# A change to a kernel

A Trainium2 kernel in Tile for eight cores. Each change is traced through the code before it is run; then its result is given, and at the end why.

## The inputs

From the reference program:

~~~python
kernel_name = 'mk_decoder_preln_d1_seqx_r4_133749'
~~~

The reference program's inputs, by name, type and shape, before any split over the cores:

~~~text
x: bfloat16 [8, 256, 512]
ctx_2048: bfloat16 [8, 256, 512]
L0_attn_Wq: bfloat16 [512, 2048]
L0_attn_Wk: bfloat16 [512, 512]
L0_attn_Wv: bfloat16 [512, 512]
L0_attn_Wo: bfloat16 [2048, 512]
L0_attn_bo: bfloat16 [512]
L0_xattn_ssm_kernel: bfloat16 [32, 512]
L0_xattn_D: bfloat16 [32]
L0_ffn_w_gate_up: bfloat16 [4096, 512]
L0_ffn_w_proj: bfloat16 [512, 2048]
~~~

## The kernel

This version passes the check below.

~~~python
import ml_dtypes
import numpy as np
import concourse.bass as bass
import concourse.tile as tile
from concourse import libnrt, mybir
from concourse.kernels.custom_comms.mesh import tile_mesh_allgather_device
F32 = mybir.dt.float32
BF = mybir.dt.bfloat16
I16 = mybir.dt.int16
ALU = mybir.AluOpType
ACTF = mybir.ActivationFunctionType
GROUPS = [list(range(8))]
NTZ = 4
LIMIT = 1e19
def input_shard_spec():
    eight = ("core_a", "core_b", "hbm")
    return {
        "x": (eight, None, None),
        "ctx_2048": (eight, None, None),
        "L0_ffn_w_gate_up": (eight, None),
        "L0_ffn_w_proj": (None, eight),
    }
def _consts():
    bf = ml_dtypes.bfloat16
    d = np.arange(128) % 64
    inv = 1.0 / 10000.0 ** ((d // 2 * 2) / 64.0)
    ang = inv[:, None] * np.arange(256)[None, :]
    cs = np.stack([np.cos(ang), np.cos(ang), np.sin(ang), np.sin(ang)], 1)
    rot = np.zeros((128, 128), np.float32)
    for i in range(64):
        rot[2 * i + 1, 2 * i] = -1.0
        rot[2 * i, 2 * i + 1] = 1.0
    ident = np.eye(128, dtype=np.float32)
    pw_ = np.zeros((128, 128), np.float32)
    for i in range(128):
        pw_[i, i % 64 * 2 + i // 64] = 1.0
    mats = np.concatenate([rot, ident, pw_], 1).astype(bf)
    slope = 2.0 ** (-(np.arange(1, 33) * 8.0 / 32))
    pos = np.arange(256.0)
    def split(v):
        hi = v.astype(np.float32).astype(bf)
        lo = (v - hi.astype(np.float64)).astype(np.float32).astype(bf)
        return hi, lo
    qa = np.zeros((4, 32, 256), bf)
    ka = np.zeros((4, 8, 256), bf)
    sh, sl = split(slope)
    bh, bl = split(-slope[:, None] * pos[None, :])
    qa[0], qa[1] = sh[:, None], sl[:, None]
    qa[2], qa[3] = bh, bl
    ka[0] = ka[1] = pos.astype(bf)[None, :]
    ka[2] = ka[3] = np.ones(256, bf)
    return cs.astype(bf), mats, qa, ka
class Buf:
    def __init__(self, pool, shape, dt, name, tag=None, bufs=1):
        self.args = (pool, shape, dt, name)
        self.tag, self.bufs = (id(pool), tag or name), bufs
        self.users, self.tile = [], None
    def __getitem__(self, k):
        if self.tile is None:
            pool, shape, dt, name = self.args
            self.tile = pool.tile(shape, dt, name=name, tag=self.tag[1], bufs=self.bufs)
        return self.tile[k]
class Order:
    def __init__(self):
        self.ops = []
        self.writers, self.readers = {}, {}
        self.pri = 0
        self.drain = None
    def __call__(self, eng, cost, fn, r=(), w=(), pri=None, lat=0.2):
        deps = set()
        k = len(self.ops)
        for x in r:
            deps.update(self.writers.get(x, ()))
            self.readers.setdefault(x, []).append(k)
        for x in w:
            deps.update(self.writers.get(x, ()))
            deps.update(self.readers.get(x, ()))
        for x in w:
            self.writers[x] = [k]
            self.readers[x] = []
        deps.discard(k)
        bufs = [x for x in dict.fromkeys((*r, *w)) if isinstance(x, Buf)]
        for x in bufs:
            x.users.append(k)
        self.ops.append((eng, cost, fn, deps, bufs, (self.pri if self.drain is None else min(self.pri, self.drain)) if pri is None else pri, lat))
    def order(self):
        n = len(self.ops)
        end, start = [None] * n, [None] * n
        free = {}
        held, left = {}, {}
        for o in self.ops:
            for b in o[4]:
                left[b] = len(b.users)
        todo = sorted(range(n), key=lambda k: (self.ops[k][5], k))
        now, seq = 0.0, []
        freed = {}
        while todo:
            moved, nxt = False, float("inf")
            busy = set()
            for k in todo:
                eng, cost, fn, deps, bufs, pri, lat = self.ops[k]
                if eng in busy:
                    continue
                engs = eng if isinstance(eng, tuple) else (eng,)
                t = free.get(eng, 0.0)
                ok = True
                for d in deps:
                    if end[d] is None:
                        ok = False
                        break
                    e2 = self.ops[d][0]
                    t = max(t, end[d] + (self.ops[d][6] if e2 != eng else (0.0 if eng in ("PE", "DMA") else 0.07)))
                if not ok:
                    continue
                need = [b for b in bufs if left[b] == len(b.users)]
                for b in need:
                    a = held.setdefault(b.tag, [])
                    if len(a) >= b.bufs:
                        o = a[-b.bufs]
                        if left[o]:
                            ok = False
                            break
                        t = max(t, freed[o])
                if not ok:
                    continue
                if t > now + 1e-9:
                    nxt = min(nxt, t)
                    continue
                for b in need:
                    held[b.tag].append(b)
                start[k], end[k] = t, now + cost
                for e in engs:
                    free[e] = max(now, free.get(e, 0.0)) + cost
                for b in bufs:
                    left[b] -= 1
                    if not left[b]:
                        freed[b] = max(end[u] for u in b.users)
                seq.append(k)
                todo.remove(k)
                moved = True
                break
            if not moved:
                assert nxt < float("inf"), ("no operation can start", now, [(k, self.ops[k][0], self.ops[k][5], self.ops[k][4] and self.ops[k][4][-1].args[3]) for k in todo[:12]])
                now = nxt
        self.end = end
        return seq
def kernel(tc: tile.TileContext, ins: dict, outs: list) -> None:
    nc = tc.nc
    cs_np, mats_np, qa_np, ka_np = _consts()
    cs_d = nc.inline_tensor(cs_np, name="c_cs")
    mats_d = nc.inline_tensor(mats_np, name="c_mats")
    qa_d = nc.inline_tensor(qa_np, name="c_qa")
    ka_d = nc.inline_tensor(ka_np, name="c_ka")
    x, ctx = ins["x"], ins["ctx_2048"]
    Wq, Wk, Wv, Wo, bo = (ins["L0_attn_" + n] for n in ("Wq", "Wk", "Wv", "Wo", "bo"))
    ker, Dv = ins["L0_xattn_ssm_kernel"], ins["L0_xattn_D"]
    wgu, wpr = ins["L0_ffn_w_gate_up"], ins["L0_ffn_w_proj"]
    out = outs[0]
    V, S, G, T, Y = nc.vector, nc.scalar, nc.gpsimd, nc.tensor, nc.sync
    kpad_d = nc.dram_tensor("kpad", [32, 640], BF)
    with (
        tc.sbuf_pool(name="st", bufs=1) as P1,
        tc.sbuf_pool(name="tmp", bufs=2) as P2,
        tc.psum_pool(name="ps", bufs=1) as PS,
        tc.manual_schedule(),
    ):
        op = Order()
        def t1(shape, dt, name, tag=None):
            return Buf(P1, shape, dt, name, tag, 1)
        def t2(shape, dt, name, tag=None, bufs=2):
            return Buf(P2, shape, dt, name, tag, bufs)
        def bank(shape, dt, name, tag):
            return Buf(PS, shape, dt, name, tag, {"cx": 2, "ps": 3}.get(tag, 1))
        def pe(n, fn, r, w):
            op("PE", n * 0.52e-3, fn, r, w)
        def load(dst, ap, src, nbytes, key=None, eng=Y, r=()):
            op("DMA", nbytes / 330e3, lambda: eng.dma_start(out=ap(), in_=src()), r, [dst] if key is None else [key, *([dst] if isinstance(dst, Buf) else [])], lat=1.6)
        K1 = 1024
        xs = t1([128, 2, 512], BF, "xs")
        gun = t1([128, 4, 512], BF, "gun", "f2")
        mats = t1([128, 384], BF, "mats")
        wk = t1([128, 4, 512], BF, "wk", "f0")
        wpn = t1([128, 4, 256], BF, "wpn", "h0")
        cs = t1([128, 4, 256], BF, "cs", "h3")
        wq = [t1([128, 4, 512], BF, f"wq{c}", f"w{c}") for c in range(4)]
        qr = t1([68, 32, 256], BF, "qr", "big1")
        kr = t1([68, 8, 256], BF, "kr")
        kp = t1([32, 640], BF, "kp")
        dsb = t1([32, 1], BF, "dsb")
        wv = t1([128, 4, 512], BF, "wv", "f1")
        cxn = t1([128, 2, 512], BF, "cxn", "h1")
        bob = t1([1, 512], BF, "bob")
        wqv = Wq.rearrange("(b p) c -> p b c", p=128)
        def gload(dst, ap, src, key):
            op("POOL", 0.5, lambda: G.dma_start(out=ap(), in_=src()), (), [key], lat=2.5)
        for b in range(2):
            load(xs, (lambda b: lambda: xs[:, b])(b), (lambda b: lambda: x[0, b * 128:(b + 1) * 128])(b), 128 * K1, key=("xs", b))
        XS = [("xs", 0), ("xs", 1)]
        load(mats, lambda: mats[:], lambda: mats_d[:, :], 96 * K1)
        load(wk, lambda: wk[:], lambda: Wk.rearrange("(b p) c -> p b c", p=128), 512 * K1)
        load(gun, lambda: gun[:], lambda: wgu.rearrange("(b p) d -> p b d", p=128), 512 * K1)
        load(cs, lambda: cs[:], lambda: cs_d[:, :, :], 256 * K1)
        def loadq(c):
            load(wq[c], lambda: wq[c][:], lambda: wqv[:, :, c * 512:(c + 1) * 512], 512 * K1)
        loadq(0)
        load(wv, lambda: wv[:], lambda: Wv.rearrange("(b p) c -> p b c", p=128), 512 * K1)
        load(wpn, lambda: wpn[:], lambda: wpr.rearrange("(b p) h -> p b h", p=128), 256 * K1)
        loadq(1)
        load(cxn, lambda: cxn[:], lambda: ctx[0].rearrange("(b p) d -> p b d", p=128), 256 * K1)
        loadq(2)
        loadq(3)
        gload(kp, lambda: kp[:, 128:640], lambda: ker[:, :], kp)
        gload(dsb, lambda: dsb[:], lambda: Dv.rearrange("(p o) -> p o", o=1), dsb)
        gload(qr, lambda: qr[64:68], lambda: qa_d[:, :, :], "qa")
        gload(kr, lambda: kr[64:68], lambda: ka_d[:, :, :], "ka")
        gload(bob, lambda: bob[:], lambda: bo.rearrange("(o c) -> o c", o=1), bob)
        def rot():
            return mats[:, 0:128]
        def idb():
            return mats[:, 128:256]
        def pwt():
            return mats[:, 256:384]
        neg30 = t1([128, 1], F32, "neg30")
        mhalf = t1([128, 1], F32, "mhalf")
        o2048 = t1([128, 1], BF, "o2048")
        v1 = t1([128, 2, 8, 65], BF, "v1")
        ones1 = t1([1, 128], BF, "ones1")
        warm = t1([128, 512], BF, "warm", "h2")
        op("DVE", 0.3, lambda: V.memset(warm[:], 0.0), (), [warm])
        op("DVE", 0.05, lambda: V.memset(neg30[:], -30.0), (), [neg30])
        op("DVE", 0.05, lambda: V.memset(mhalf[:], -0.5), (), [mhalf])
        op("DVE", 0.05, lambda: V.memset(o2048[:], 1.0 / 2048), (), [o2048])
        op("POOL", 0.1, lambda: G.memset(v1[:, :, :, 64:65], 1.0), (), ["v1o"])
        op("POOL", 0.1, lambda: G.memset(ones1[:], 1.0), (), [ones1])
        op("POOL", 0.1, lambda: G.memset(kp[:, 0:128], 0.0), (), ["kpz"])
        pw = bank([128, 512], F32, "pw", "cv")
        def warmup():
            for k in range(13):
                T.matmul(out=pw[:], lhsT=warm[:, 0:128], rhs=warm[:], start=True, stop=True)
        op("PE", 5.2, warmup, [warm], [pw])
        def layernorm(src, dst, rk, wk_, psum=False, flat=None):
            bs = t2([128, 6], F32, "bs")
            mv = t2([128, 2], F32, "mv")
            ve = t2([128, 1], F32, "ve")
            rs = t2([128, 1], F32, "rs")
            op("DVE", 0.6, lambda: V.bn_stats(out=bs[:], in_=(flat or src)()), rk, [bs])
            op("DVE", 0.08, lambda: V.bn_aggr(out=mv[:], in_=bs[:]), [bs], [mv])
            op("DVE", 0.07, lambda: V.tensor_scalar(out=ve[:], in0=mv[:, 1:2], scalar1=1e-5, scalar2=None, op0=ALU.add), [mv], [ve])
            op("POOL", 0.51, lambda: G.tensor_tensor(out=rs[:], in0=ve[:], in1=mhalf[:, 0:1], op=ALU.pow), [ve, mhalf], [rs])
            op("DVE", 0.72 if psum else 0.33, lambda: V.tensor_scalar(out=dst(), in0=src(), scalar1=mv[:, 0:1], scalar2=rs[:], op0=ALU.subtract, op1=ALU.mult), [*rk, mv, rs], wk_)
        op.pri = 0
        xnT = t1([128, 4, 256], BF, "xnT")
        def ln1(b):
            xn = t2([128, 512], BF, "xn")
            layernorm(lambda: xs[:, b], lambda: xn[:], [("xs", b)], [xn])
            pt = bank([128, 4, 128], BF, "pt", "cx")
            def tr():
                for d in range(4):
                    T.transpose(out=pt[:, d], in_=xn[:, d * 128:(d + 1) * 128], identity=idb())
            pe(512, tr, [xn, mats], [pt])
            op("DVE", 0.33, lambda: V.tensor_copy(out=xnT[:, :, b * 128:(b + 1) * 128], in_=pt[:]), [pt], [("xnT", b)])
        ln1(0)
        ln1(1)
        XN = [("xnT", 0), ("xnT", 1)]
        def rope(ps, dst, key, fast=False):
            qb = t2([128, 2, 256], BF, "qb", bufs=3)
            pr = bank([128, 2, 256], F32, "pr", "pr")
            ta = t2([128, 2, 256], BF, "ta", bufs=3)
            tb = t2([128, 2, 256], BF, "tb")
            op.drain = 9
            op("ACT", 0.48, lambda: S.copy(out=qb[:], in_=ps[:]), [ps], [qb])
            pe(512, lambda: T.matmul(out=pr[:], lhsT=rot(), rhs=qb[:], start=True, stop=True), [qb, mats], [pr])
            if fast:
                op("DVE", 0.335, lambda: V.tensor_tensor(out=ta[:], in0=qb[:], in1=cs[:, 0:2], op=ALU.mult), [qb, cs], [ta])
            else:
                op("POOL", 1.11, lambda: G.tensor_tensor(out=ta[:], in0=qb[:], in1=cs[:, 0:2], op=ALU.mult), [qb, cs], [ta])
            op("DVE", 0.6, lambda: V.tensor_tensor(out=tb[:], in0=pr[:], in1=cs[:, 2:4], op=ALU.mult), [pr, cs], [tb])
            op("DVE", 0.335, lambda: V.tensor_tensor(out=dst(0), in0=ta[0:64], in1=tb[0:64], op=ALU.add), [ta, tb], [(key, 0)])
            op("DVE", 0.335, lambda: V.tensor_tensor(out=dst(1), in0=ta[64:128], in1=tb[64:128], op=ALU.add), [ta, tb], [(key, 1)])
            op.drain = None
        def proj(name, lhs, keys, tag="pq"):
            pk = bank([128, 2, 256], F32, name, tag)
            def mm():
                for j in range(2):
                    for d in range(4):
                        T.matmul(out=pk[:, j], lhsT=lhs(j, d), rhs=xnT[:, d], start=(d == 0), stop=(d == 3))
            pe(2048, mm, keys + XN, [pk])
            return pk
        def kproj(half):
            pk = proj("pk", lambda j, d: wk[:, d, (half * 2 + j) * 128:(half * 2 + j + 1) * 128], [wk], ("pq", "cv")[half])
            rope(pk, lambda t: kr[0:64].rearrange("p (b t) s -> p t b s", t=2)[:, t, half * 2:half * 2 + 2], f"kr{half}", True)
        def qproj(g):
            pq = proj("pq", lambda j, d: wq[g // 2][:, d, (g * 2 + j) % 4 * 128:((g * 2 + j) % 4 + 1) * 128], [wq[g // 2]])
            rope(pq, lambda t: qr[0:64].rearrange("p (b t) s -> p t b s", t=2)[:, t, g * 2:g * 2 + 2], f"qr{g}", g < 2)
        def vproj(b):
            pv = bank([128, 8, 64], F32, "pv", "ps")
            def mm():
                for d in range(4):
                    T.matmul(out=pv[:], lhsT=xnT[:, d, b * 128:(b + 1) * 128], rhs=wv[:, d], start=(d == 0), stop=(d == 3))
            pe(2048, mm, [wv, *XN], [pv])
            op("ACT", 0.48, lambda: S.copy(out=v1[:, b, :, 0:64], in_=pv[:]), [pv], [("v1", b)])
        ctxT = t1([128, 16, 2, 128], BF, "ctxT")
        rden = t1([128, 2, 32], F32, "rden")
        def probs(g, sb, tb, s_, pair):
            ps = bank([128, 4, 128], F32, "ps", "ps")
            kk = [(f"kr{g // 4}", 0), (f"kr{g // 4}", 1), (f"qr{g}", 0), (f"qr{g}", 1), "qa", "ka"]
            pe(512, lambda: T.matmul(out=ps[:], lhsT=kr[:, g, tb * 128:(tb + 1) * 128], rhs=qr[:, 4 * g:4 * g + 4, s_], start=True, stop=True), kk, [ps])
            op.drain = 9
            op("ACT", 0.48, lambda: S.activation(out=ps[:], in_=ps[:], func=ACTF.Tanh, scale=1.0 / 240), [ps], [ps])
            op("ACT", 0.57, lambda: S.activation(out=pair[:, tb], in_=ps[:], func=ACTF.Exp, scale=30.0, bias=neg30[:]), [ps, neg30, pair], [("pT", g, sb, tb)])
            if tb == sb:
                op("POOL", 0.58, lambda: G.affine_select(out=pair[:, tb], in_=pair[:, tb], pattern=[[0, 4], [1, 128]], compare_op=ALU.is_ge, fill=0.0, base=0, channel_multiplier=-1), [pair, ("pT", g, sb, tb)], [("pT", g, sb, tb)])
            op.drain = None
            return ("pT", g, sb, tb)
        def attn(g, sb):
            nt = sb + 1
            s_ = slice(sb * 128, sb * 128 + 128)
            pc = bank([128, 4, 65], F32, "pc", "cx")
            cn = t2([128, 256], BF, "cn", bufs=2)
            px = bank([128, 2, 128], BF, "px", "cx")
            pTs = [None] * nt
            pair = t2([128, nt, 4, 128], BF, f"pT{sb}", bufs=2)
            for tb in range(nt - 1, -1, -1):
                pTs[tb] = probs(g, sb, tb, s_, pair)
            op.drain = 9
            def mm():
                for h in range(4):
                    for tb in range(nt):
                        T.matmul(out=pc[:, h], lhsT=pair[:, tb, h], rhs=v1[:, tb, g], start=(tb == 0), stop=(tb == nt - 1))
            pe(80 * 4 * nt, mm, ["v1o", pair, *pTs, *[("v1", b) for b in range(nt)]], [pc])
            rk = ("rd", g, sb)
            op("DVE", 0.1, lambda: V.reciprocal(out=rden[:, sb, 4 * g:4 * g + 4], in_=pc[:, :, 64]), [pc], [rk])
            op("DVE", 0.335, lambda: V.tensor_tensor(
                out=cn[:].rearrange("p (h e) -> p h e", h=4), in0=pc[:, :, 0:64],
                in1=rden[:, sb, 4 * g:4 * g + 4].unsqueeze(2).to_broadcast([128, 4, 64]), op=ALU.mult), [pc, rk], [cn])
            def tr():
                for j in range(2):
                    T.transpose(out=px[:, j], in_=cn[:, j * 128:(j + 1) * 128], identity=idb())
            op.drain = 8
            pe(256, tr, [cn, mats], [px])
            if sb:
                op("DVE", 0.2, lambda: V.tensor_copy(out=ctxT[:, 2 * g:2 * g + 2, sb], in_=px[:]), [px], [("ctxT", g, sb)])
            else:
                op("ACT", 0.26, lambda: S.copy(out=ctxT[:, 2 * g:2 * g + 2, sb], in_=px[:]), [px], [("ctxT", g, sb)])
            op.drain = None
        onesb = t1([128, 1], F32, "onesb")
        op("POOL", 0.1, lambda: G.memset(onesb[:], 1.0), (), [onesb])
        ENG4 = (mybir.EngineType.SP, mybir.EngineType.PE, mybir.EngineType.Activation, mybir.EngineType.DVE, mybir.EngineType.Pool)
        def guard(sb, po, redo):
            big = t2([128, 1], F32, "big")
            bad = t2([128, 1], F32, "bad")
            flag = t1([1, 1], mybir.dt.int32, f"flag{sb}")
            pfl = bank([128, 512], F32, "pfl", "cx")
            RD = [("rd", g, sb) for g in range(8)]
            op("DVE", 0.1, lambda: V.reduce_max(out=big[:], in_=rden[:, sb], axis=mybir.AxisListType.X), RD, [big])
            op("DVE", 0.07, lambda: V.tensor_scalar(out=bad[:], in0=big[:], scalar1=LIMIT, scalar2=None, op0=ALU.is_gt), [big], [bad])
            op("PE", 0.1, lambda: T.matmul(out=pfl[0:1, 0:1], lhsT=bad[:], rhs=onesb[:], start=True, stop=True), [bad, onesb], [pfl])
            op("DVE", 0.07, lambda: V.tensor_copy(out=flag[:], in_=pfl[0:1, 0:1]), [pfl], [flag])
            ps = bank([128, 2, 256], F32, "psg", "ps")
            px = bank([128, 2, 128], BF, "pxg", "cx")
            tt = t2([128, 2, 256], F32, "tt", bufs=1)
            pair = t2([128, 2, 2, 128], BF, "pairg", "tb")
            pncn = t2([128, 384], BF, "pncn", "tb")
            mx = t2([128, 2], F32, "mx", bufs=1)
            qs = slice(sb * 128, sb * 128 + 128)
            n = 128 * (sb + 1)
            def heads(g, k):
                pn, cn = pncn[:, 0:n], pncn[:, 256:384]
                qf, kf, vf, cf = (t[:].rearrange(r) for t, r in ((qr, "p h s -> p (h s)"), (kr, "p g s -> p (g s)"), (v1, "p b g e -> p b (g e)"), (ctxT, "p k b s -> p (k b s)")))
                for h in range(2):
                    T.matmul(out=ps[:, h, 0:n], lhsT=qf[:, bass.ds(g * 1024 + (2 * k + h) * 256 + sb * 128, 128)], rhs=kf[:, bass.ds(g * 256, n)], start=True, stop=True)
                S.activation(out=tt[:, :, 0:n], in_=ps[:, :, 0:n], func=ACTF.Tanh, scale=1.0 / 240)
                G.affine_select(out=tt[:, :, qs], in_=tt[:, :, qs], pattern=[[0, 2], [-1, 128]], compare_op=ALU.is_ge, fill=-1e30, base=0, channel_multiplier=1)
                V.reduce_max(out=mx[:], in_=tt[:, :, 0:n], axis=mybir.AxisListType.X)
                V.tensor_scalar(out=mx[:], in0=mx[:], scalar1=-30.0, scalar2=None, op0=ALU.mult)
                for h in range(2):
                    S.activation(out=pn, in_=tt[:, h, 0:n], func=ACTF.Exp, scale=30.0, bias=mx[:, h:h + 1])
                    for tb in range(sb + 1):
                        T.transpose(out=px[:, tb], in_=pn[:, tb * 128:(tb + 1) * 128], identity=idb())
                    V.tensor_copy(out=pair[:, 0:sb + 1, h], in_=px[:, 0:sb + 1])
                pc = ps[:].rearrange("p a b -> p (a b)")[:, 0:130].rearrange("p (h e) -> p h e", h=2)
                for h in range(2):
                    for tb in range(sb + 1):
                        T.matmul(out=pc[:, h], lhsT=pair[:, tb, h], rhs=vf[:, tb, bass.ds(g * 65, 65)], start=(tb == 0), stop=(tb == sb))
                V.reciprocal(out=mx[:], in_=pc[:, :, 64])
                V.tensor_tensor(out=cn.rearrange("p (h e) -> p h e", h=2), in0=pc[:, :, 0:64], in1=mx[:].unsqueeze(2).to_broadcast([128, 2, 64]), op=ALU.mult)
                T.transpose(out=px[:, 0], in_=cn, identity=idb())
                V.tensor_copy(out=cf[:, bass.ds(g * 512 + k * 256 + sb * 128, 128)], in_=px[:, 0])
            def f():
                v = nc.values_load(flag[0:1, 0:1], engines=ENG4, skip_runtime_bounds_check_because="only compared with 0")
                with tc.If(v > 0, preferred_fallthrough_block=False):
                    with tc.For_i(0, 8) as g:
                        heads(g, 0)
                        heads(g, 1)
                    for k in redo:
                        k()
            op(("PE", "ACT", "DVE", "POOL"), 0.8, f, [flag, ps, px, tt, pair, pncn, mx, po, qr, kr, v1, ctxT, mats, *wo], [po])
        mine = t1([128, 3072], BF, "mine")
        qz = t1([128, 2, 24, 64, 2], BF, "qz")
        wsc = t1([128, 2, 48], BF, "wsc")
        def quant_in(src, rk, k0, abs_):
            def f(i, func):
                return lambda: S.activation(out=qz[:, i, k0:k0 + 4].rearrange("p k e g -> p k g e"), in_=src().rearrange("p (k g e) -> p k g e", g=2, e=64), func=func)
            if abs_:
                op("ACT", 0.52, f(0, ACTF.Abs), [rk], [("mk", k0)])
            else:
                op("ACT", 0.52, f(1, ACTF.Sign), [rk], [("sg", k0)])
        def quant_sum(k0, n):
            pa = bank([128, 48], F32, "pabs", "cv")
            def mm():
                for e in range(64):
                    T.matmul(out=pa[:, 0:2 * n], lhsT=idb(), rhs=qz[:, 0, k0:k0 + n, e], start=(e == 0), stop=(e == 63))
            op("PE", 2.0, mm, [mats, *[("mk", k) for k in range(k0, k0 + n, 4)]], [pa])
            c_ = slice(2 * k0, 2 * k0 + 2 * n)
            op("DVE", 0.08, lambda: V.tensor_scalar(out=wsc[:, 0, c_], in0=pa[:, 0:2 * n], scalar1=1.0 / 64, scalar2=1e-8, op0=ALU.mult, op1=ALU.max), [pa], [("wsc", k0)])
            op("DVE", 0.08, lambda: V.tensor_scalar(out=wsc[:, 1, c_], in0=wsc[:, 0, c_], scalar1=0.5, scalar2=None, op0=ALU.mult), [("wsc", k0)], [("wsh", k0)])
        def quant_blocks(k0, sk):
            def sc_(i):
                return wsc[:, i, 2 * k0:2 * k0 + 8].rearrange("p (k o g) -> p k o g", o=1, g=2).to_broadcast([128, 4, 64, 2])
            def tt(o, i0, i1, alu):
                return lambda: V.tensor_tensor(out=qz[:, o, k0:k0 + 4], in0=qz[:, i0, k0:k0 + 4], in1=i1(), op=alu)
            op("DVE", 0.335, tt(0, 0, lambda: sc_(1), ALU.is_gt), [("mk", k0), ("wsh", sk)], [("mk", k0)])
            op("DVE", 0.335, tt(1, 1, lambda: sc_(0), ALU.mult), [("sg", k0), ("wsc", sk)], [("sg", k0)])
            op("DVE", 0.335, tt(1, 1, lambda: qz[:, 0, k0:k0 + 4], ALU.mult), [("mk", k0), ("sg", k0)], [("sg", k0)])
        def quant_t(off, nk, k0, ident, key):
            for k in range(nk):
                qt(off, nk, k0, ident, key, k)
        def qt(off, nk, k0, ident, key, k):
            px = bank([128, 4, 128], BF, "pxq", "cv")
            def tr():
                for b in range(4):
                    T.transpose(out=px[:, b], in_=qz[:, 1, k0 + b * nk + k].rearrange("p e g -> p (e g)"), identity=ident())
            pe(512, tr, [mats, *[("sg", q) for q in range(k0, k0 + 4 * nk, 4)]], [px])
            dst = lambda: mine[:, off + k * 512:off + (k + 1) * 512].rearrange("p (b r) -> p b r", b=4)
            if k % 2:
                op("ACT", 0.48, lambda: S.copy(out=dst(), in_=px[:]), [px], [(key, k)])
            else:
                op("DVE", 0.33, lambda: V.tensor_copy(out=dst(), in_=px[:]), [px], [(key, k)])
        every = t1([128, 8, 3072], BF, "every")
        def gather(lo, hi, rk, key):
            op("DMA", (hi - lo) * 11.65 / 2048, lambda: tile_mesh_allgather_device(tc, every[:, :, lo:hi], mine[:, lo:hi], "R p f -> S p R f", replica_groups=GROUPS), rk, [key], lat=1.5)
        cT = t1([128, 4, 16, 32], BF, "cT")
        kv = t1([128, 4, 36, 32], BF, "kv")
        Wc = t1([128, 4, 32, 36], BF, "Wc")
        tzs = {}
        def kpad():
            op("DVE", 0.1, lambda: V.tensor_tensor(out=kp[:, 128:129], in0=kp[:, 128:129], in1=dsb[:], op=ALU.add), [kp, dsb], [kp])
            op("DMA", 0.15, lambda: Y.dma_start(out=kpad_d[:, :], in_=kp[:]), [kp, "kpz"], ["kpad"], lat=2.0)
        def tload(c):
            tz = tzs[c] = t2([128, 4, 512], BF, "tz", bufs=NTZ)
            load(tz, lambda: tz[:], lambda: bass.AP(kpad_d, c * 4 * 640 + 1, [[1, 128], [640, 4], [1, 512]]), 512 * K1, r=["kpad"])
        def convprep(b):
            px = bank([128, 4, 128], BF, "pxc", "cx")
            cxr = t2([128, 4, 128], BF, "cxr", "xn")
            def rev():
                src = cxn[:, b]
                G.tensor_copy(out=cxr[:], in_=bass.AP(src.tensor, src.offset + 127, [list(src.ap[0]), [128, 4], [-1, 128]]))
            def tr():
                for d in range(4):
                    T.transpose(out=px[:, d], in_=cxr[:, d], identity=idb())
            op("POOL", 0.55, rev, [cxn], [cxr])
            pe(512, tr, [cxr, mats], [px])
            pxv = lambda: px[:].rearrange("p d (h i) -> p d i h", i=8)
            op("DVE", 0.6, lambda: V.tensor_copy(out=cT[:, :, 0:8, b * 16:(b + 1) * 16], in_=pxv()), [px], [("cT", b)])
            op("ACT", 0.48, lambda: S.copy(out=cT[:, :, 8:16, b * 16:(b + 1) * 16], in_=pxv()), [px], [("cU", b)])
        CT = [("cT", 0), ("cT", 1), ("cU", 0), ("cU", 1)]
        def kvprod(dl, e, parts):
            n = 4 // parts
            for k in range(parts):
                kvp(dl, e, k * n, (k + 1) * n)
        def kvp(dl, e, a, b):
            eng = V if e == "DVE" else G
            m = 4 if dl == 4 else 8
            op(e, (b - a) * m / 8 * (0.155 if e == "DVE" else 0.55), lambda: eng.tensor_tensor(out=kv[:, a:b, dl * 8:dl * 8 + m], in0=cT[:, a:b, 0:m], in1=cT[:, a:b, dl:dl + m], op=ALU.mult), CT, [("kv", dl, a)])
        def conv(c):
            for h2 in range(2):
                conv2(c, h2)
        def conv2(c, h2):
            tz = tzs[c]
            pcv = bank([128, 2, 4, 36], F32, "pcv", "cv")
            h0 = c * 4 + h2 * 2
            def mm():
                for h in range(2):
                    for lag in range(4):
                        T.matmul(out=pcv[:, h, lag:4], lhsT=tz[:, h2 * 2 + h, lag * 128:(lag + 1) * 128], rhs=kv[:, 0:4 - lag, :, h0 + h], start=(lag == 0), stop=(lag == 3))
            kvk = [k for k in op.writers if isinstance(k, tuple) and k[0] == "kv"]
            pe(720, mm, [tz, *kvk], [pcv])
            op.drain = 9
            op("DVE", 0.37, lambda: V.tensor_copy(out=Wc[:, :, h0:h0 + 2].rearrange("p b h e -> p h b e"), in_=pcv[:]), [pcv], [("Wc", h0)])
            op.drain = None
        wov = Wo.rearrange("(b p) c -> p b c", p=128)
        wo = []
        def wload(c):
            w = t1([128, 4, 512], BF, f"wo{c}", f"w{c}")
            load(w, lambda: w[:], lambda: wov[:, c * 4:(c + 1) * 4], 512 * K1)
            wo.append(w)
        x2s, xfT = [], []
        PRODS = [(0, 0), (1, 1), (1, 0), (2, 1), (2, 0), (3, 1), (3, 0), (4, 1)]
        def tail(sb):
            po = bank([128, 512], F32, "po", ("pq", "pr")[sb])
            def init():
                T.matmul(out=po[:], lhsT=ones1[:], rhs=bob[:], start=True, stop=False)
                T.matmul(out=po[:], lhsT=idb(), rhs=xs[:, sb], start=False, stop=False)
            pe(1024, init, [ones1, bob, mats, xs, *XS, *([("qr7", 0), ("qr7", 1), ("ctxT", 0, 1)] if sb else [("qr7", 0), ("qr7", 1), ("ctxT", 0, 0)])], [po])
            def omm(g):
                def f():
                    for blk in (2 * g, 2 * g + 1):
                        T.matmul(out=po[:], lhsT=ctxT[:, blk, sb], rhs=wo[blk // 4][:, blk % 4], start=False, stop=(blk == 15))
                return f
            for g in range(8):
                pe(1024, omm(g), [("ctxT", g, sb), wo[g // 2]], [po])
            guard(sb, po, [init, *[omm(g) for g in range(8)]])
            xn = t2([128, 512], BF, "xn")
            layernorm(lambda: po[:], lambda: xn[:], [po], [xn], True)
            pt = bank([128, 4, 128], BF, "ptq", "cx")
            def tr():
                for d in range(4):
                    T.transpose(out=pt[:, d], in_=xn[:, d * 128:(d + 1) * 128], identity=idb())
            pe(512, tr, [xn, mats], [pt])
            qn = t1([128, 4, 16, 16], BF, f"qn_{sb}")
            ptv = lambda: pt[:].rearrange("p d (h i) -> p d h i", i=8)
            op("DVE", 0.33, lambda: V.tensor_copy(out=qn[:, :, :, 0:8], in_=ptv()), [pt], [("qn", sb, 0)])
            op("ACT", 0.48, lambda: S.copy(out=qn[:, :, :, 8:16], in_=ptv()), [pt], [("qn", sb, 1)])
            for k in range(8):
                prod(sb, k, po, qn)
            xf = t2([128, 512], BF, "xf", "xn")
            layernorm(lambda: po[:].rearrange("p (k g e) -> p k g e", g=2, e=64), lambda: xf[:].rearrange("p (k e g) -> p k g e", g=2, e=64), [po], [xf], True, lambda: po[:])
            pf = bank([128, 4, 128], BF, "ptf", "cx")
            def tr2():
                for d in range(4):
                    T.transpose(out=pf[:, d], in_=xf[:, d * 128:(d + 1) * 128], identity=idb())
            pe(512, tr2, [xf, mats], [pf])
            xT = t1([128, 4, 128], BF, f"xT_{sb}")
            op("ACT", 0.48, lambda: S.copy(out=xT[:], in_=pf[:]), [pf], [xT])
            x2 = t1([128, 512], F32, f"x2_{sb}", f"h{2 * sb + 1}")
            op("ACT", 0.48, lambda: S.copy(out=x2[:], in_=po[:]), [po], [x2])
            x2s.append(x2)
            xfT.append(xT)
        def prod(sb, k, po, qn):
            dl, fwd = PRODS[k]
            hs_ = slice(sb * 16, sb * 16 + 16)
            M = t2([128, 4, 16, 8], BF, "M", "ta", bufs=3)
            c0 = dl * 8
            def mul(o0, o1, ci, qi):
                V.tensor_tensor(out=M[:, :, :, o0:o1], in0=Wc[:, :, hs_, c0 + ci:c0 + ci + o1 - o0], in1=qn[:, :, :, qi:qi + o1 - o0], op=ALU.mult)
            def f():
                if dl == 4:
                    mul(0, 4, 0, 4)
                    mul(4, 8, 0, 8)
                elif dl == 0 or fwd:
                    mul(0, 8, 0, dl)
                else:
                    mul(dl, 8, 0, 0)
                    mul(0, dl, 8 - dl, 8 - dl)
            def acc():
                for lb in range(4):
                    T.matmul(out=po[:, lb * 128:(lb + 1) * 128], lhsT=M[:, lb].rearrange("p h j -> p (h j)"), rhs=idb(), start=False, stop=(k == 7 and lb == 3), skip_group_check=True)
            op("DVE", 0.34 if dl == 0 or fwd and dl < 4 else 0.41, f, [("qn", sb, 0), ("qn", sb, 1), *[("Wc", h) for h in range(sb * 16, sb * 16 + 16, 2)]], [M])
            pe(512, acc, [M, mats], [po])
        osb = t1([128, 2, 512], BF, "osb")
        def eg(r, d, c):
            return every[:, r, d * 512 + c * 128:d * 512 + (c + 1) * 128]
        def ffn(sb):
            hT = t1([128, 16, 128], BF, f"hT_{sb}", f"f{2 * sb}")
            hq = t1([128, 16, 128], BF, f"hq_{sb}", "f1")
            pf = [bank([128, 256], F32, f"pf{ch}", (("pq", "cv"), ("pq", "pr"))[sb][ch]) for ch in range(2)]
            for q in range(4):
                ffn_in(sb, q, hT, hq)
            def down(q, ch):
                def f():
                    for j in range(4 * q, 4 * q + 4):
                        o = 2048 + j % 2 * 512 + ch * 256
                        T.matmul(out=pf[ch][:], lhsT=hT[:, j], rhs=every[:, j // 2, o:o + 256], start=(j == 0), stop=(j == 15))
                return f
            pss = bank([128, 1], F32, "pss", "cx")
            def ssq(q):
                def f():
                    for j in range(4 * q, 4 * q + 4):
                        T.matmul(out=pss[:], lhsT=hq[:, j], rhs=o2048[:], start=(j == 0), stop=(j == 15))
                return f
            for q in range(4):
                pe(1024, down(q, 0), [("hT", sb, q), hT, "AG2"], [pf[0]])
            for q in range(4):
                op("PE", 0.13, ssq(q), [("hq", sb, q), o2048, hq], [pss])
            for q in range(4):
                pe(1024, down(q, 1), [("hT", sb, q), hT, "AG2"], [pf[1]])
            e1 = t2([128, 1], F32, "e1")
            iv = t2([128, 1], F32, "iv")
            op("DVE", 0.07, lambda: V.tensor_scalar(out=e1[:], in0=pss[:], scalar1=float(np.finfo(np.float32).eps), scalar2=1.0 if sb else 4.0, op0=ALU.add, op1=ALU.mult), [pss], [e1])
            op("POOL", 0.51, lambda: G.tensor_tensor(out=iv[:], in0=e1[:], in1=mhalf[:, 0:1], op=ALU.pow), [e1, mhalf], [iv])
            def fin(ch):
                c_ = slice(ch * 256, ch * 256 + 256)
                op("DVE", 0.36, lambda: V.scalar_tensor_tensor(out=osb[:, sb, c_], in0=pf[ch][:], scalar=iv[:], in1=x2s[sb][:, c_], op0=ALU.mult, op1=ALU.add), [pf[ch], iv, x2s[sb]], [("osb", sb, ch)])
            fin(0)
            fin(1)
        def ffn_in(sb, q, hT, hq):
            pg = [bank([128, 4, 128], F32, f"pg{half}", "ps") for half in range(2)]
            sg_ = t2([128, 4, 128], BF, "sg_", "qb", bufs=3)
            def mm(half):
                def f():
                    for c in range(4):
                        for d in range(4):
                            T.matmul(out=pg[half][:, c], lhsT=eg(half * 4 + q, d, c), rhs=xfT[sb][:, d], start=(d == 0), stop=(d == 3))
                return f
            pe(2048, mm(0), [xfT[sb], "AG1"], [pg[0]])
            pe(2048, mm(1), [xfT[sb], "AG1"], [pg[1]])
            h_ = lambda: hT[:, 4 * q:4 * q + 4]
            if sb:
                op("ACT", 0.48, lambda: S.activation(out=sg_[:], in_=pg[0][:], func=ACTF.Silu), [pg[0]], [sg_])
            else:
                op("ACT", 0.48, lambda: S.activation(out=sg_[:], in_=pg[0][:], func=ACTF.Tanh, scale=0.5), [pg[0]], [sg_])
                op("DVE", 0.62, lambda: V.scalar_tensor_tensor(out=sg_[:], in0=sg_[:], scalar=1.0, in1=pg[0][:], op0=ALU.add, op1=ALU.mult), [sg_, pg[0]], [sg_])
            op("DVE", 0.6, lambda: V.tensor_tensor(out=h_(), in0=sg_[:], in1=pg[1][:], op=ALU.mult), [sg_, pg[1], hT], [("hT", sb, q)])
            op("ACT", 0.52, lambda: S.activation(out=hq[:, 4 * q:4 * q + 4], in_=h_(), func=ACTF.Square, scale=1.0 if sb else 0.5), [("hT", sb, q), hT, hq], [("hq", sb, q)])
        op.pri = 1
        kproj(0)
        kproj(1)
        op.pri = 2
        vproj(0)
        for g in range(8):
            op.pri = 10 + g
            qproj(g)
            attn(g, 0)
            if g == 1:
                vproj(1)
        op.pri = 11.5
        gsrc = [(lambda b: lambda: gun[:, b])(b) for b in range(4)]
        wsrc = [(lambda b: lambda: wpn[:, 2 * b:2 * b + 2].rearrange("p b h -> p (b h)"))(b) for b in range(2)]
        for b in range(4):
            quant_in(gsrc[b], gun, 4 * b, True)
        for b in range(2):
            quant_in(wsrc[b], wpn, 16 + 4 * b, True)
        quant_sum(0, 24)
        for b in range(4):
            quant_in(gsrc[b], gun, 4 * b, False)
        for k0 in range(0, 16, 4):
            quant_blocks(k0, 0)
        quant_t(0, 4, 0, pwt, "mg")
        op.pri = -1
        kpad()
        op.pri = 4
        for c in range(4):
            tload(c)
        op.pri = 12.5
        convprep(0)
        convprep(1)
        op.pri = 13.5
        kvprod(0, "DVE", 2)
        kvprod(3, "POOL", 4)
        kvprod(1, "DVE", 2)
        kvprod(2, "DVE", 2)
        kvprod(4, "POOL", 4)
        op.pri = 15.5
        for b in range(2):
            quant_in(wsrc[b], wpn, 16 + 4 * b, False)
        quant_blocks(16, 0)
        quant_blocks(20, 0)
        quant_t(2048, 2, 16, idb, "mw")
        op.pri = 5
        for c in range(4):
            wload(c)
        op.pri = 6
        gather(0, 2048, [("mg", k) for k in range(4)], "AG1")
        op.pri = 14.5
        for c in range(4):
            conv(c)
        op.pri = 5.5
        for c in range(4, 8):
            tload(c)
        op.pri = 18
        gather(2048, 3072, [("mw", k) for k in range(2)], "AG2")
        for g in range(8):
            op.pri = 20 + g
            attn(g, 1)
        for c in range(4, 8):
            op.pri = 24.5
            conv(c)
        op.pri = 21.5
        tail(0)
        op.pri = 30
        tail(1)
        op.pri = 40
        ffn(0)
        n0 = len(op.ops)
        op.pri = 41
        ffn(1)
        seq = op.order()
        cuts = [next(k for k in range(len(op.ops)) if key in op.writers and k in op.writers[key]) for key in (("osb", 0, 1), ("osb", 1, 0), ("osb", 1, 1))]
        pieces = [(0, 0, 512), (1, 0, 256), (1, 256, 512)]
        todo = list(seq)
        def emit(upto):
            while True:
                k = todo.pop(0)
                op.ops[k][2]()
                if k == upto:
                    break
        emit(cuts[0])
        allo = P1.tile([128, 8, 2, 512], BF, name="allo", tag="big1")
        outv = out.rearrange("r (b p) d -> b p r d", b=2)
        with tc.collective(replica_groups=GROUPS, shared_outs=[allo[:]], sems=3) as cc:
            for i, (sb, lo, hi) in enumerate(pieces):
                if i:
                    emit(cuts[i])
                for arm in tc.SwitchCoreId([mybir.EngineType.Pool, mybir.EngineType.SP], n=256):
                    rank = arm.logical % 8
                    base = arm.logical - rank
                    phys = [libnrt.logical_to_physical_core_id(base + r, arm.node_id_4, trn_type="TRN2") for r in range(8)]
                    masks = [libnrt.get_dma_mask_from_physical(phys[r], phys[0]) for r in range(8)]
                    if rank == 0:
                        if i == 0:
                            cc.wait_entry_barrier(synchronizes=[allo[:]])
                        G.tensor_copy(out=allo[:, 0, sb, lo:hi], in_=osb[:, sb, lo:hi])
                        cc.wait_inc(cc.sems[i], sum(bin(m).count("1") for m in masks[1:]), acquire=[allo[:, :, sb, lo:hi]])
                        Y.dma_start(out=outv[sb, :, :, lo:hi], in_=allo[:, :, sb, lo:hi])
                    else:
                        pa = libnrt.PhysicalAddress.from_phys(phys[0], node_id=arm.node_id_4)
                        cc.remote_dma(allo[:, rank, sb, lo:hi], osb[:, sb, lo:hi], remote_sem=cc.sems[i], pid=pa.pnc, routing_id=pa.rid, dma_engine_mask=masks[rank])
        assert not todo
~~~

## The check

Each version is built for the chip and then run in the instruction-level simulator with its race detector on. The run must end, and the outputs must be finite and agree with the reference within bounds. A version can fail by a data race, a semaphore race, a deadlock, NaN or inf, wrong values, a read of memory that it has not written, or a refusal by the build. The simulator fills memory that was never written with NaN and refuses most reads of bytes that still belong to an earlier tile. Tile gives a tile its slot at its first write; tiles of one tag take their slots in the order in which the code first writes them, while other ready work may be reordered; a deadlock over slots is found when the kernel is built.

## Change 1, to the kernel above

~~~diff
--- before.py
+++ after.py
@@ -1,3 +1,4 @@
+from bisect import insort
 import ml_dtypes
 import numpy as np
 import concourse.bass as bass
@@ -10,6 +11,180 @@
 ALU = mybir.AluOpType
 ACTF = mybir.ActivationFunctionType
 GROUPS = [list(range(8))]
+PRI = {
+    '-1|DMA|kp': 16.695,
+    '-1|DVE|dsb': 16.711,
+    '0|DMA|cs': 16.48,
+    '0|DMA|cxn': 19.755,
+    '0|DMA|gun': 12.799,
+    '0|DMA|mats': 14.185,
+    '0|DMA|wk': 17.023,
+    '0|DMA|wpn': 17.786,
+    '0|DMA|wq0': 17.786,
+    '0|DMA|wq1': 20.674,
+    '0|DMA|wq2': 22.933,
+    '0|DMA|wq3': 28.5,
+    '0|DMA|wv': 17.786,
+    '0|DMA|xs': 4.394,
+    '0|DVE|bs': 1.399,
+    '0|DVE|mhalf': 30.231,
+    '0|DVE|mv': 18.821,
+    '0|DVE|neg30': 20.584,
+    '0|DVE|o2048': 37.576,
+    '0|DVE|pt': 12.735,
+    '0|DVE|ve': 25.108,
+    '0|DVE|warm': 19.471,
+    '0|DVE|xn': 10.451,
+    '0|PE|pt': 17.442,
+    '0|PE|pw': 30.93,
+    '0|POOL|?': 31.082,
+    '0|POOL|bob': 32.304,
+    '0|POOL|dsb': 22.818,
+    '0|POOL|kp': 30.911,
+    '0|POOL|ones1': 7.989,
+    '0|POOL|onesb': 9.653,
+    '0|POOL|rs': 47.71,
+    '10|PE|pq': -2.218,
+    '10|PE|ps': -1.662,
+    '11.5|ACT|gun': 27.12,
+    '11.5|ACT|pxq': 36.564,
+    '11.5|ACT|wpn': 15.059,
+    '11.5|DVE|?': 18.704,
+    '11.5|DVE|pabs': -3.036,
+    '11.5|DVE|pxq': 17.554,
+    '11.5|PE|pabs': 10.561,
+    '11.5|PE|pxq': 7.725,
+    '11|ACT|pv': 29.534,
+    '11|PE|pq': 2.033,
+    '11|PE|ps': 15.254,
+    '11|PE|pv': 17.577,
+    '12.5|ACT|pxc': 25.405,
+    '12.5|DVE|pxc': 27.035,
+    '12.5|PE|pxc': 18.81,
+    '12.5|POOL|cxr': 31.092,
+    '12|PE|pq': 14.962,
+    '12|PE|ps': 23.12,
+    '13.5|DVE|?': 25.649,
+    '13.5|POOL|?': 17.879,
+    '13|PE|pq': 28.495,
+    '13|PE|ps': 8.884,
+    '14.5|PE|pcv': 2.164,
+    '14|PE|pq': 51.357,
+    '14|PE|ps': 25.717,
+    '15.5|ACT|pxq': 26.979,
+    '15.5|ACT|wpn': 26.872,
+    '15.5|DVE|?': 32.901,
+    '15.5|DVE|pxq': -12.425,
+    '15.5|PE|pxq': 9.777,
+    '15|PE|pq': 43.823,
+    '15|PE|ps': 24.721,
+    '16|PE|pq': 19.253,
+    '16|PE|ps': -13.286,
+    '17|PE|pq': 44.849,
+    '17|PE|ps': 6.168,
+    '18|DMA|?': 20.55,
+    '1|ACT|qb': -1.197,
+    '1|DVE|ta': 40.541,
+    '1|DVE|tb': 21.101,
+    '1|PE|pk': 26.047,
+    '1|PE|pr': -13.182,
+    '20|PE|ps': 25.428,
+    '21.5|ACT|ptq': 27.487,
+    '21.5|ACT|x2_0': 27.507,
+    '21.5|ACT|xT_0': 5.986,
+    '21.5|ALL|wo3': 17.325,
+    '21.5|DVE|M': 24.291,
+    '21.5|DVE|bad': 5.735,
+    '21.5|DVE|big': 7.838,
+    '21.5|DVE|bs': 23.693,
+    '21.5|DVE|flag0': 39.446,
+    '21.5|DVE|mv': -4.916,
+    '21.5|DVE|ptq': 9.511,
+    '21.5|DVE|ve': -8.91,
+    '21.5|DVE|xf': 3.971,
+    '21.5|DVE|xn': 14.95,
+    '21.5|PE|pfl': -0.922,
+    '21.5|PE|po': 19.095,
+    '21.5|PE|ptf': 16.795,
+    '21.5|PE|ptq': 14.096,
+    '21.5|POOL|rs': 31.735,
+    '21|PE|ps': 27.299,
+    '22|PE|ps': 31.637,
+    '23|PE|ps': 31.843,
+    '24.5|PE|pcv': 35.311,
+    '24|PE|ps': 32.459,
+    '25|PE|ps': 41.96,
+    '26|PE|ps': 30.84,
+    '27|PE|ps': 39.129,
+    '2|ACT|pv': 10.727,
+    '2|PE|pv': 0.403,
+    '30|ACT|ptq': 14.25,
+    '30|ACT|x2_1': 35.526,
+    '30|ACT|xT_1': 24.563,
+    '30|ALL|wo3': 24.595,
+    '30|DVE|M': 22.717,
+    '30|DVE|bad': 12.639,
+    '30|DVE|big': 3.605,
+    '30|DVE|bs': 30.608,
+    '30|DVE|flag1': 16.104,
+    '30|DVE|mv': 26.519,
+    '30|DVE|ptq': 37.966,
+    '30|DVE|ve': 15.716,
+    '30|DVE|xf': 35.446,
+    '30|DVE|xn': 42.385,
+    '30|PE|pfl': 26.392,
+    '30|PE|po': 44.667,
+    '30|PE|ptf': 37.091,
+    '30|PE|ptq': 38.114,
+    '30|POOL|rs': 26.787,
+    '40|ACT|hq_0': 6.974,
+    '40|ACT|sg_': -30.049,
+    '40|DVE|e1': 43.657,
+    '40|DVE|hT_0': 23.297,
+    '40|DVE|pg0': 44.336,
+    '40|DVE|x2_0': 26.826,
+    '40|PE|pf0': 49.494,
+    '40|PE|pf1': 47.736,
+    '40|PE|pg0': 41.552,
+    '40|PE|pg1': 46.805,
+    '40|PE|pss': -8.555,
+    '40|POOL|iv': 17.724,
+    '41|ACT|hq_1': 18.389,
+    '41|ACT|sg_': 7.7,
+    '41|DVE|e1': 40.418,
+    '41|DVE|hT_1': -7.47,
+    '41|DVE|x2_1': -0.14,
+    '41|PE|pf0': 5.38,
+    '41|PE|pf1': 28.792,
+    '41|PE|pg0': -25.381,
+    '41|PE|pg1': -7.068,
+    '41|PE|pss': -28.517,
+    '41|POOL|iv': 15.685,
+    '4|DMA|tz': 36.746,
+    '5.5|DMA|tz': 43.577,
+    '5|DMA|wo0': 43.206,
+    '5|DMA|wo1': 33.242,
+    '5|DMA|wo2': 55.855,
+    '5|DMA|wo3': 41.652,
+    '6|DMA|?': 25.943,
+    '8|ACT|px': 0.646,
+    '8|DVE|px': 23.102,
+    '8|PE|px': -11.104,
+    '9|ACT|pT0': -1.749,
+    '9|ACT|pT1': 2.291,
+    '9|ACT|ps': 37.116,
+    '9|ACT|qb': -16.234,
+    '9|DVE|cn': -4.666,
+    '9|DVE|pc': 8.918,
+    '9|DVE|pcv': 17.299,
+    '9|DVE|ta': 36.626,
+    '9|DVE|tb': 16.501,
+    '9|PE|pc': 1.929,
+    '9|PE|pr': 3.521,
+    '9|POOL|pT0': 5.417,
+    '9|POOL|pT1': -0.434,
+    '9|POOL|ta': -1.159,
+}
 NTZ = 4
 LIMIT = 1e19
 def input_shard_spec():
@@ -82,39 +257,36 @@
         bufs = [x for x in dict.fromkeys((*r, *w)) if isinstance(x, Buf)]
         for x in bufs:
             x.users.append(k)
-        self.ops.append((eng, cost, fn, deps, bufs, (self.pri if self.drain is None else min(self.pri, self.drain)) if pri is None else pri, lat))
+        if pri is None:
+            pri = self.pri if self.drain is None else min(self.pri, self.drain)
+        key = "%g|%s|%s" % (pri, eng if isinstance(eng, str) else "ALL", bufs[-1].args[3] if bufs else "?")
+        self.ops.append((eng, cost, fn, deps, bufs, PRI.get(key, pri), lat))
     def order(self):
         n = len(self.ops)
         end, start = [None] * n, [None] * n
-        free = {}
+        free, freed = {}, {}
         held, left = {}, {}
-        for o in self.ops:
+        after = [[] for _ in range(n)]
+        wait = [len(o[3]) for o in self.ops]
+        for k, o in enumerate(self.ops):
+            for d in o[3]:
+                after[d].append(k)
             for b in o[4]:
                 left[b] = len(b.users)
-        todo = sorted(range(n), key=lambda k: (self.ops[k][5], k))
+        early = [0.0] * n
+        ready = sorted((self.ops[k][5], k) for k in range(n) if not wait[k])
         now, seq = 0.0, []
-        freed = {}
-        while todo:
-            moved, nxt = False, float("inf")
-            busy = set()
-            for k in todo:
+        while len(seq) < n:
+            pick, nxt = None, float("inf")
+            for item in ready:
+                k = item[1]
                 eng, cost, fn, deps, bufs, pri, lat = self.ops[k]
-                if eng in busy:
-                    continue
                 engs = eng if isinstance(eng, tuple) else (eng,)
-                t = free.get(eng, 0.0)
+                t = max(early[k], free.get(eng, 0.0))
                 ok = True
-                for d in deps:
-                    if end[d] is None:
-                        ok = False
-                        break
-                    e2 = self.ops[d][0]
-                    t = max(t, end[d] + (self.ops[d][6] if e2 != eng else (0.0 if eng in ("PE", "DMA") else 0.07)))
-                if not ok:
-                    continue
                 need = [b for b in bufs if left[b] == len(b.users)]
                 for b in need:
-                    a = held.setdefault(b.tag, [])
+                    a = held.get(b.tag, ())
                     if len(a) >= b.bufs:
                         o = a[-b.bufs]
                         if left[o]:
@@ -126,22 +298,29 @@
                 if t > now + 1e-9:
                     nxt = min(nxt, t)
                     continue
-                for b in need:
-                    held[b.tag].append(b)
-                start[k], end[k] = t, now + cost
-                for e in engs:
-                    free[e] = max(now, free.get(e, 0.0)) + cost
-                for b in bufs:
-                    left[b] -= 1
-                    if not left[b]:
-                        freed[b] = max(end[u] for u in b.users)
-                seq.append(k)
-                todo.remove(k)
-                moved = True
+                pick = item
                 break
-            if not moved:
-                assert nxt < float("inf"), ("no operation can start", now, [(k, self.ops[k][0], self.ops[k][5], self.ops[k][4] and self.ops[k][4][-1].args[3]) for k in todo[:12]])
+            if pick is None:
+                assert nxt < float("inf"), ("no operation can start", now, [(k, self.ops[k][0], p) for p, k in ready[:12]])
                 now = nxt
+                continue
+            ready.remove(pick)
+            for b in need:
+                held.setdefault(b.tag, []).append(b)
+            start[k], end[k] = now, now + cost
+            for e in engs:
+                free[e] = max(now, free.get(e, 0.0)) + cost
+            for b in bufs:
+                left[b] -= 1
+                if not left[b]:
+                    freed[b] = max(end[u] for u in b.users)
+            seq.append(k)
+            for d in after[k]:
+                e2 = self.ops[d][0]
+                early[d] = max(early[d], end[k] + (lat if e2 != eng else (0.0 if eng in ("PE", "DMA") else 0.07)))
+                wait[d] -= 1
+                if not wait[d]:
+                    insort(ready, (self.ops[d][5], d))
         self.end = end
         return seq
 def kernel(tc: tile.TileContext, ins: dict, outs: list) -> None:
@@ -394,7 +573,7 @@
                         heads(g, 1)
                     for k in redo:
                         k()
-            op(("PE", "ACT", "DVE", "POOL"), 0.8, f, [flag, ps, px, tt, pair, pncn, mx, po, qr, kr, v1, ctxT, mats, *wo], [po])
+            op(("PE", "ACT", "DVE", "POOL"), 1.0, f, [flag, ps, px, tt, pair, pncn, mx, po, qr, kr, v1, ctxT, mats, *wo], [po])
         mine = t1([128, 3072], BF, "mine")
         qz = t1([128, 2, 24, 64, 2], BF, "qz")
         wsc = t1([128, 2, 48], BF, "wsc")
@@ -685,22 +864,20 @@
         op.pri = 41
         ffn(1)
         seq = op.order()
-        cuts = [next(k for k in range(len(op.ops)) if key in op.writers and k in op.writers[key]) for key in (("osb", 0, 1), ("osb", 1, 0), ("osb", 1, 1))]
-        pieces = [(0, 0, 512), (1, 0, 256), (1, 256, 512)]
+        done = sorted((seq.index(op.writers[("osb", sb, ch)][0]), sb, ch) for sb in range(2) for ch in range(2))
+        cuts = [seq[d[0]] for d in done]
+        pieces = [(sb, ch * 256, ch * 256 + 256) for _, sb, ch in done]
         todo = list(seq)
         def emit(upto):
-            while True:
-                k = todo.pop(0)
-                op.ops[k][2]()
-                if k == upto:
-                    break
+            while upto in todo:
+                op.ops[todo.pop(0)][2]()
         emit(cuts[0])
         allo = P1.tile([128, 8, 2, 512], BF, name="allo", tag="big1")
         outv = out.rearrange("r (b p) d -> b p r d", b=2)
-        with tc.collective(replica_groups=GROUPS, shared_outs=[allo[:]], sems=3) as cc:
+        with tc.collective(replica_groups=GROUPS, shared_outs=[allo[:]], sems=4) as cc:
             for i, (sb, lo, hi) in enumerate(pieces):
                 if i:
-                    emit(cuts[i])
+                    emit(cuts[i] if i < 3 else seq[-1])
                 for arm in tc.SwitchCoreId([mybir.EngineType.Pool, mybir.EngineType.SP], n=256):
                     rank = arm.logical % 8
                     base = arm.logical - rank
~~~

### Trace

1. The diff, in order.
 - Import of `insort`, and a table `PRI` of 170-odd float priorities keyed "priority|engine|last buffer name".
 - `Order.__call__`: the default priority is computed as before, then replaced by `PRI.get(key, pri)`.
 - `order()`: rewritten with a ready list, `wait` counts, `after` lists and `early` times. It decides the issue order, and hence the first writes, for every tag.
 - Guard op: modelled cost 0.8 to 1.0. No instruction changes.
 - `cuts`/`pieces`: four pieces of 256 columns, sorted by position in `seq`. `emit` loops `while upto in todo`.
 - `sems=4`; the last piece does `emit(seq[-1])`.

2. Is the new scheduler still topological? `wait = [len(o[3]) for o in self.ops]` counts a set of deps, and `after[d].append(k)` is filled once per dep. A successor enters `ready` only at `if not wait[k]` initially or after `wait[d] -= 1` reaches 0. First trip: only dep-free ops (loads, memsets) are in `ready`. Middle trip: a QK matmul appears after both `kr` halves, both `qr` halves, "qa" and "ka". Last trip: `len(seq) == n`. After `break`, `need`, `engs`, `bufs` and `lat` still belong to the picked item. `early[d]` uses the finished op's `lat`, as the old code used `self.ops[d][6]`. Every recorded dep is therefore emitted before its reader.

3. Does any correctness order rest on priority alone, now that priorities are scattered? The accumulation chains are the candidates. `init`, the eight `omm`, and the eight `acc` all have `po` in `w`, so each depends on the previous writer. Layernorm reads `po`, so `acc` waits for it. `down(q, ch)` writes `pf[ch]` and `ssq(q)` writes `pss`, chained q = 0..3, so `start=(j == 0)` still comes first. The convolution and attention groups each sit inside one op. Each accumulator has its own bank: [128,256] F32 is 1 KiB, padded to a bank. A `first_mm` clears bits over a whole bank, as the Trainium skill's PSUM page states, but no other group opens in these banks meanwhile. Nothing reorders here.

4. Are string-keyed data complete? `kpad` reads `kp` and "kpz"; `tload` has `r=["kpad"]`; `conv2` collects all ("kv", ...) keys at trace time, after the `kvprod` calls; `prod` names the eight ("Wc", h) keys of its half, 0..14 or 16..30. The gathers take all "mg" or both "mw" keys. AG2 at 20.55 may precede AG1 at 25.943, but they use disjoint columns 2048:3072 and 0:2048, and all cores build the same order. These hold.

5. Do slots of shared tags survive the new order? A new buffer is admitted only if `a[-b.bufs]` has `left[o]` zero, so the previous holder's users are all already in `seq`. Tags w0..w3: `wq` priorities 17.786, 20.674, 22.933, 28.5 precede `wo` 43.206, 33.242, 55.855, 41.652, so the single DMA line takes each `wq` first. Tags h1 and h3: `x2_0` follows `po`'s products, hence `Wc`, `kv`, `cT`, `cxr`, hence the last `cxn` read. `x2_1` follows all ropes, so `cs` is finished. `hq_0` and `hq_1` on f1 are held apart by the `ssq` users.

6. The guard takes two buffers of tag "tb" (`pair`, `pncn`) in one op, while both are tested against the same `a[-2]`. Could `a[-1]` still be live? For guard(0) the last holders are rope `tb` tiles. `po` needs ("ctxT", g, 0) for all g, which needs both halves of every `qr{g}` and of the `kr` keys they read; so every rope up to g = 7 and both k ropes have consumed `tb`. kr1 is used by g = 4..7. For guard(1) the previous holders belong to guard(0), one op, or again to finished ropes. The double request closes on `for g in range(8): pe(1024, omm(g), [("ctxT", g, sb), ...`.

7. The guard's engine is a tuple, so `free.get(eng, 0.0)` gives 0.0. That may place it early in model time, but `early[k]` and `wait` still hold it behind flag and `po`. Only the time estimate is loose.

8. Now the tail. `done` sorts four (position, sb, ch), so the positions of `cuts` in `seq` rise strictly. Trip i=0: `emit(cuts[0])` pops through the first osb op. i=1 and 2: `emit(cuts[i])`. i=3: `emit(seq[-1])` pops everything left, including `cuts[3]`, so `assert not todo` holds. Each `("osb", sb, ch)` has one writer, and that op is emitted before its piece is copied or sent. The pieces tile 2 x 512 columns exactly.

9. Semaphores: `cc.sems[i]` for i = 0..3 with `sems=4`, one per piece; the wait count sums masks of ranks 1..7 as before. No two pieces share a count. The DMA page warns that two in-flight DMAs on one semaphore can fill each other's count; separate semaphores keep that away. The `wait_entry_barrier` still occurs once, at i = 0, in rank 0's arm. Rank 0's Pool or SP may block on piece 0, but other ranks send piece 0 without needing anything later from rank 0: both gathers precede any osb op through "AG1"/"AG2".

10. `allo` takes tag "big1" from `qr`, after `cuts[0]`. The first cut is now possibly (0,0), slightly before (0,1). Could guard(1), which reads `qr`, be emitted afterwards? No explicit dep forbids it, so priorities must be traced. Guard(1) needs `omm` of half 1 (44.667), then `big` 3.605, `bad` 12.639, `pfl` 26.392, flag 16.104, op 24.595. The down matmuls of ffn(0) sit at 49.494 and 47.736, behind all of these on PE. Second-half attention has scores at 25.4 to 42, and exp, context and transposes at about 2 and below.

11. Would that attention be starved past ffn(0)? Its ACT work is about 2 x 1.05 x 8 = 17 us. ffn(0) cannot start until guard(0), two layernorms and eight products of half 0 pass, roughly 10 us with ACT mostly idle. Then ffn(0) needs four rounds of about 2.1 us PE, using about 1 us ACT each, plus the low-priority down passes. Attention's ACT operations fit in those gaps, having also been ready since `qr`. By the estimate guard(1) precedes the first osb op; the exact sequence is not computed by hand. The same gap for (0,1) against (0,0) is a single DVE op plus the last down chain.

12. Weighing. No arithmetic, tile shape or bank changed; data order follows explicit deps; semaphores are separate. The riskiest access is `allo` reusing `qr`'s bytes before guard(1), which would show as a slot deadlock; `'30|PE|po': 44.667` below `'40|PE|pf0': 49.494` closes it in the estimate rather than by a dep. A pass is the forecast.

Verdict before the run: it passes the check (chance of passing: 85 in 100).

### Result

The version passed the check.

## Why change 1 passed

A near version read memory that it had not written, or went out of bounds:

~~~text
concourse.bass_interp.WorkerFailure: Worker process crashed during simulation: 8 (exit code 1)
Worker 8 raised RuntimeError: Attempt to read data for sbuf tensor osb_1767 (id: 190) accessed memory that's partially uninitialized
~~~

From that version to this one:

~~~diff
--- before.py
+++ after.py
@@ -865,20 +865,18 @@
         ffn(1)
         seq = op.order()
-        cuts = [next(k for k in range(len(op.ops)) if key in op.writers and k in op.writers[key]) for key in (("osb", 0, 1), ("osb", 1, 0), ("osb", 1, 1))]
-        pieces = [(0, 0, 512), (1, 0, 256), (1, 256, 512)]
+        done = sorted((seq.index(op.writers[("osb", sb, ch)][0]), sb, ch) for sb in range(2) for ch in range(2))
+        cuts = [seq[d[0]] for d in done]
+        pieces = [(sb, ch * 256, ch * 256 + 256) for _, sb, ch in done]
         todo = list(seq)
         def emit(upto):
-            while True:
-                k = todo.pop(0)
-                op.ops[k][2]()
-                if k == upto:
-                    break
+            while upto in todo:
+                op.ops[todo.pop(0)][2]()
         emit(cuts[0])
         allo = P1.tile([128, 8, 2, 512], BF, name="allo", tag="big1")
         outv = out.rearrange("r (b p) d -> b p r d", b=2)
-        with tc.collective(replica_groups=GROUPS, shared_outs=[allo[:]], sems=3) as cc:
+        with tc.collective(replica_groups=GROUPS, shared_outs=[allo[:]], sems=4) as cc:
             for i, (sb, lo, hi) in enumerate(pieces):
                 if i:
-                    emit(cuts[i] if i < 2 else seq[-1])
+                    emit(cuts[i] if i < 3 else seq[-1])
                 for arm in tc.SwitchCoreId([mybir.EngineType.Pool, mybir.EngineType.SP], n=256):
                     rank = arm.logical % 8
~~~

The likeliest break is a piece copied or sent before its columns of `osb` are written, because the new priorities need not keep the old order of the four `osb` writers. Here `done` sorts the writers by their place in `seq`, `cuts` and `pieces` both come from `done`, and each piece is exactly the 256 columns its cut writes. Pieces 0 to 2 are preceded by `emit(cuts[i])`; the last is preceded by `emit(seq[-1])`.

The near version kept `(0, 0, 512)` and cut only at `("osb", 0, 1)`. Its pieces 1 and 2 are covered: one by its own cut, the other by `emit(seq[-1])`. So only piece 0 can be short, which happens when `("osb", 0, 1)` is emitted before `("osb", 0, 0)`. The table gives `'40|PE|pf1': 47.736` ahead of `'40|PE|pf0': 49.494`, which favours that order. The message, `osb_1767` "partially uninitialized", fits half-written columns, and no other piece can give it.

In the kernel before the change, equal priority 40 and the index tie-break put channel 0 first, so cutting at channel 1 covered both. The deciding rule comes from the code: the copy or send must be emitted after the writer of every column it reads. The message confirms it.

The trace in hindsight. The forecast was right. Step 8 decided it: one writer per `("osb", sb, ch)`, emitted before its piece, whatever the order. Step 12 named `allo` over `qr` as riskiest, whereas the near run broke at `osb`; step 8 had already closed that. Steps 10 and 11 rest on estimates ("not computed by hand"), and step 10 left open that `(0,0)` leads, while the table and the near message point to `(0,1)`. The pass settles that `allo` gets its slot with this schedule, and that the guard's two "tb" buffers cause no deadlock. Chip behaviour: not run.

To carry over. When a change reorders operations by a priority table, check that each send is cut after the writers of all the columns it reads, rather than after the writer that used to come last.
